# A change to a kernel

A Trainium2 kernel in raw Bass. Each change is traced through the code before it is run; then its result is given, and at the end why.

## The inputs

From the reference program:

~~~python
kernel_name = 'mk_xattn_ffn_d4_seqx_r8_c213b9'
~~~

The reference program's inputs, by name, type and shape:

~~~text
x: float32 [32, 64, 128]
ctx_1024: float32 [32, 64, 128]
_lenS2: int32 [32]
mask_BxS2_bk0: bool [32, 64]
L0_xattn_igate_w: float32 [4, 384]
L0_xattn_igate_b: float32 [4]
L0_xattn_fgate_w: float32 [4, 384]
L0_xattn_fgate_b: float32 [4]
L0_xattn_out_w: float32 [128]
L0_ffn_router_w: float32 [8, 128]
L0_ffn_w1: float32 [8, 256, 128]
L0_ffn_b1: float32 [8, 256]
L0_ffn_w2: float32 [8, 128, 256]
L0_ffn_b2: float32 [8, 128]
L1_xattn_Wq: float32 [128, 1024]
L1_xattn_Wk: float32 [128, 1024]
L1_xattn_Wv: float32 [128, 1024]
L1_xattn_Wo: float32 [1024, 128]
L1_xattn_q_norm_w: float32 [64]
L1_xattn_k_norm_w: float32 [64]
L1_ffn_gate_w: float32 [8, 128]
L1_ffn_up_w: float32 [8, 128, 128]
L1_ffn_up_b: float32 [8, 128]
L1_ffn_down_w: float32 [8, 128, 128]
L1_ffn_down_b: float32 [8, 128]
L1_ffn_sh_up_w: float32 [128, 128]
L1_ffn_sh_up_b: float32 [128]
L1_ffn_sh_down_w: float32 [128, 128]
L1_ffn_sh_down_b: float32 [128]
L2_xattn_sa_wq: float32 [128, 1024]
L2_xattn_sa_wk: float32 [128, 1024]
L2_xattn_sa_wv: float32 [128, 1024]
L2_xattn_sa_wo: float32 [1024, 128]
L2_xattn_sa_bo: float32 [128]
L2_xattn_ca_wq: float32 [128, 1024]
L2_xattn_ca_wk: float32 [128, 1024]
L2_xattn_ca_wv: float32 [128, 1024]
L2_xattn_ca_wo: float32 [1024, 128]
L2_xattn_ca_bo: float32 [128]
L2_xattn_ln1_g: float32 [128]
L2_xattn_ln1_b: float32 [128]
L2_xattn_ln2_g: float32 [128]
L2_xattn_ln2_b: float32 [128]
L2_xattn_ln3_g: float32 [128]
L2_xattn_ln3_b: float32 [128]
L2_xattn_fc1_w: float32 [128, 512]
L2_xattn_fc1_b: float32 [512]
L2_xattn_fc2_w: float32 [512, 128]
L2_xattn_fc2_b: float32 [128]
L2_ffn_ternary_weight: int32 [128, 128]
L2_ffn_bias: float32 [128]
L2_ffn_act_scale: float32 []
L3_xattn_Wq: float32 [128, 128]
L3_xattn_bq: float32 [128]
L3_xattn_Wk: float32 [128, 128]
L3_xattn_bk: float32 [128]
L3_xattn_Wv: float32 [128, 128]
L3_xattn_bv: float32 [128]
L3_xattn_Wo: float32 [128, 128]
L3_xattn_bo: float32 [128]
L3_ffn_W_in: float32 [128, 512]
L3_ffn_b_in: float32 [512]
L3_ffn_W_out: float32 [512, 128]
L3_ffn_b_out: float32 [128]
~~~

## The kernel

This version passes the check below. Parts that the changes do not touch are left out, as marked.

~~~python
from contextlib import ExitStack
import concourse.bass as bass
from concourse import mybir
F32 = mybir.dt.float32
I32 = mybir.dt.int32
U32 = mybir.dt.uint32
U8 = mybir.dt.uint8
ALU = mybir.AluOpType
ACT = mybir.ActivationFunctionType
AX = mybir.AxisListType.X
ABSMAX = bass.bass_isa.ReduceOp.absmax
P = 128
B, S, D = 32, 64, 128
T = B * S
TILES = T // P
PAIRS = TILES // 2
# ... lines 17 to 23 left out
SECTIONS = [
# ... lines 25 to 31 left out
    ("l3_wq", 128), ("l3_wk", 128), ("l3_wv", 128), ("l3_wo", 128), ("l3_qkvb", 3),
# ... lines 33 to 35 left out
ROWS = ["out_w", "sa_bo", "ca_bo", "ln1_g", "ln1_b", "ln2_g", "ln2_b", "ln3_g", "ln3_b", "fc2_b",
        "tern_b", "l3_bo", "l3_bout"]
class Stage:
    def __init__(self, index, units, before, sems, reps=PAIRS, ring=6, shift=0, banks=None):
# ... lines 40 to 73 left out
def build_program(nc, wpack, x_in, ctxT_in, rows_in, moeb_in, lens_in, mask_in, tern_in, scale_in, out,
                  layers=8):
    es = ExitStack()
    with es:
# ... lines 78 to 86 left out
        def w(name):
            a, n = wcol[name]
            return W[:, a:a + n]
        x_all = sb("x_all", [P, TILES, D])
        xT_all = sb("xT_all", [P, T])
        ctxT_all = sb("ctxT_all", [P, T])
        tok_all = sb("tok_all", [P, TILES, D])
        neg_len = sb("neg_len", [P, T])
        neg_mask = sb("neg_mask", [P, T])
        rows = sb("rows", [P, len(ROWS), D])
        moeb = sb("moeb", [9, 2, D])
        ternw = sb("ternw", [P, D])
# ... lines 99 to 101 left out
        xn = sb("xn", [P, 2, D])
        xr = sb("xr", [P, 2, D])
        st = sb("st", [P, 2, 6])
        mv = sb("mv", [P, 2, 2])
        var = sb("var", [P, 2])
        rstd = sb("rstd", [P, 2])
# ... lines 108 to 130 left out
        eps = sb("eps", [P, 1])
# ... lines 132 to 134 left out
        ybank = bank(6)[:, 0:PT].rearrange("p (u d) -> p u d", u=2)
# ... lines 136 to 138 left out
        tern_i = work[:, 11008:11008 + D].bitcast(I32)
        def row(name, n=2):
            i = ROWS.index(name)
            return rows[:, i:i + 1, :].to_broadcast([P, n, D])
        def pair(ap3, p):
            return ap3[:, bass.ds(2 * p, 2), :]
# ... lines 145 to 158 left out
        xn_ready = sem("xn_ready")
# ... lines 160 to 163 left out
        var_ready = sem("var_ready")
# ... lines 165 to 232 left out
        banks3 = {"s00": 2, "s01": 3, "s10": 0, "s11": 1, "o": 4, "qk": 5, "p00": 2, "p01": 3, "v": 4, "p10": 0,
                  "p11": 1, "o_last": 4}
        queries1, first2, second2 = [("qk", "a")], [("s00", "v"), ("s01", "v")], [("s10", "v"), ("s11", "v")]
        turned3 = [("p00", "a"), ("p01", "a"), ("v", "v"), ("p10", "a"), ("p11", "a")]
        att3.pro = stage(queries1 + first2, 1, banks=banks3)
        att3.one = stage(second2 + queries1 + turned3 + first2, 1, banks=banks3)
        att3.body = stage([("o", "v")] + second2 + queries1 + turned3 + first2, PAIRS - 2, banks=banks3)
        att3.epi = stage([("o", "v")] + second2 + turned3 + [("o_last", "v")], 1, banks=banks3)
        hid3 = stage([(f"up{c}", "a") for c in range(4)], PAIRS // 2)
        out3 = stage([])
        plan = {0: [], 1: [lstm], 2: [moe0], 3: [att1], 4: [moe1], 5: [satt, catt, ffn2], 6: [tern], 7: [att3],
                8: [hid3, out3]}
        run = [s for k in range(layers + 1) for s in plan[k]]
        weight_group = {lstm: 0, moe0: 1, att1: 2, moe1: 3}
        class Handoff:
            def __init__(self, name, n):
                self.sem, self.n = sem(name), n
            def at(self, p, k):
                return self.sem, p * self.n + k
        main = (st[:], mv[:], var[:], rstd[:])
        inner = (small[:, 0:12].rearrange("p (u n) -> p u n", u=2), small[:, 12:16].rearrange("p (u n) -> p u n", u=2),
# ... lines 254 to 260 stand in the diff
            v.drain()
# ... lines 262 to 274 stand in the diff
        for s in [first] + run:
            per = {ffn2: 2, lstm: 1}.get(s, 1)
            if s in (hid3, out3):
                per = 0
            roots[s] = (count, per)
            count += 4 if s is first else per * PAIRS
        def root(s, p, k):
            return p * roots[s][1] + (roots[s][0] + k)
        def take_root(g, s, p, k):
            take_root_of(g, root(s, p, k), main)
        def take_root_of(g, value, held):
            g.wait_ge(var_ready, value)
            _, _, var, rstd = held
            g.tensor_tensor(rstd, var, nhalf[:, 0:2], ALU.pow).then_inc(rstd_ready, 1)
        def store_normed(v, s, p):
            pass
        def turn_normed(pe, g, read=None):
            pe.wait_ge(xn_ready, g)
            pe.wait_ge(xt_stored, g)
            for u in range(2):
                ins = pe.transpose(xtbank[:, u * P:(u + 1) * P], xn[:, u, :], ident[:])
                if read and u == 0:
                    ins.then_inc(read, 1)
            ins.then_inc(xt_filled, 1)
# ... lines 299 to 304 left out
        def g_of(s, p):
            return p + PAIRS * stages_run.index(s)
# ... lines 307 to 339 left out
        normed = (xn, xr)
# ... lines 341 to 363 left out
        def first_vector(v):
            def stats(c):
                v.wait_ge(x_in_done[c // 2], 16)
                for t in range(4 * c, 4 * c + 4):
                    v.bn_stats(st16[:, t, :], x_all[:, t, :])
# ... lines 369 to 372 left out
                v.tensor_scalar(var16[:, 4 * c:4 * c + 4], mv16[:, 4 * c:4 * c + 4, 1], 1e-5, None, ALU.add) \
                    .then_inc(var_ready, 1)
            def apply(p):
# ... lines 376 to 378 left out
                for u in range(2):
                    t = 2 * p + u
                    ins = v.tensor_scalar(normed[p % 2][:, u, :], x_all[:, t, :], mv16[:, t, 0:1], rstd16[:, t:t + 1],
                                          ALU.subtract, ALU.mult)
                ins.then_inc(xn_ready, 1)
# ... lines 384 to 404 left out
            v.scalar_tensor_tensor(out=lstm_center.rearrange("p (h e) -> p h e", h=4),
                                   in0=quarter[:, :, None].to_broadcast([P, 4, 32]), scalar=-1.0 / 32,
# ... lines 407 to 409 left out
            v.tensor_scalar(lstm_ow.rearrange("p (u d) -> p u d", u=2), row("out_w"), 1.0, None, ALU.add) \
# ... lines 411 to 418 left out
            v.tensor_tensor(neg_len[:].rearrange("p (b k) -> p b k", k=S),
                            iseq[:, None, :].to_broadcast([P, B, S]),
                            lensf[:, :, None].to_broadcast([P, B, S]), ALU.is_ge)
# ... lines 422 to 431 left out
        def first_tensor(pe):
# ... lines 433 to 451 left out
            for p in range(PAIRS):
                pe.wait_ge(xn_ready, p + 1)
# ... lines 454 to 467 left out
        def lstm_tensor(pe):
# ... lines 469 to 526 left out
            for p in range(PAIRS):
# ... lines 528 to 534 left out
                if p >= 2:
                    turn_normed(pe, g_of(s, p) - 1)
        def lstm_tensor_late(pe):
            turn_normed(pe, g_of(lstm, PAIRS - 1))
        def lstm_scalar(act):
# ... lines 540 to 549 left out
            act.activation(lstm_z, rows_bank[:, PT:2 * PT], ACT.Identity, bias=w("gate_bias")[0:64, 1:2])
            act.activation(lstm_ig, rows_bank[:, 0:PT], ACT.Identity, bias=w("gate_bias")[0:64, 0:1]) \
# ... lines 552 to 556 left out
            act.activation(lstm_e, lstm_e, ACT.Ln, bias=1.0).then_inc(ln_made, 1)
# ... lines 558 to 576 left out
        def lstm_vector(v, opening):
# ... lines 578 to 604 left out
            def scale(p):
# ... lines 606 to 608 left out
                v.tensor_tensor(lstm_n[p % 2].rearrange("p (g e) -> p g e", e=32),
                                bank(s.bank(f"n{p}"))[:, 0:264].rearrange("p (g e) -> p g e", e=33)[:, :, 0:32],
                                lstm_hq[:, :, None].to_broadcast([P, 8, 32]), ALU.mult).then_inc(dve_emptied, 1)
                v.drain().then_inc(scaled.sem, 1)
            def residual(p):
                v.wait_ge(*weighted.at(p, 1))
                v.tensor_tensor(pair(x_all, p), lstm_w[p % 2], pair(x_all, p), ALU.add)
                v.drain()
                norm_stats(v, pair(x_all, p))
            def ending(p):
                v.wait_ge(xt_filled, g_of(s, p) + BUMP)
                norm_apply(v, pair(x_all, p), xn, root(s, p, 1)).then_inc(xn_ready, 1)
# ... lines 621 to 624 left out
            v.scalar_tensor_tensor(out=lstm_lf, in0=lstm_z, scalar=0.0, in1=lstm_e, op0=ALU.min, op1=ALU.subtract)
# ... lines 626 to 629 left out
            v.tensor_tensor(lstm_g, lstm_ig, lstm_cs, ALU.subtract).then_inc(g_made, 1)
# ... lines 631 to 633 left out
            for f in range(2):
                v.tensor_tensor(lstm_rhs[32:64, f, :, :, :],
                                lstm_G[32:64, P * f:P * f + P].rearrange("p (b q) -> p b q", b=2)[:, :, None, :]
                                .to_broadcast([32, 2, 4, S]),
                                neg_hsel[32:64, None, :, None].to_broadcast([32, 2, 4, S]), ALU.mult) \
# ... lines 639 to 658 left out
        def lstm_pool(g):
            s = lstm
            def queries(p):
# ... lines 662 to 664 left out
                g.tensor_tensor(lstm_q[p % 2], cols(xT_all, p)[:, None, :].to_broadcast([P, 2, PT]),
                                qmask[:, :, None].to_broadcast([P, 2, PT]), ALU.mult)
                g.drain().then_inc(staged, 1)
            def spread(p):
                g.wait_ge(g_made, 1)
                f, t = p // 4, 2 * (p % 4)
                g.tensor_tensor(lstm_lhs[0:32, 2 * p:2 * p + 2, :],
                                lstm_g[0:32, None, P * f:P * f + P].to_broadcast([32, 2, P]),
                                tsel[0:32, t:t + 2, None].to_broadcast([32, 2, P]), ALU.mult)
                g.drain().then_inc(lhs_made.sem, 1)
            def selectors(f, lo, hi):
                g.tensor_copy(lstm_lhs[64:128, 8 * f + lo:8 * f + hi, :].rearrange("p t (b k) -> p (t b) k", b=2),
                              ident[64:128, None, 64:128].to_broadcast([64, 2 * (hi - lo), S]))
                g.drain()
                g.tensor_copy(lstm_lhs[32:64, 8 * f + lo:8 * f + hi, :],
                              tsel[32:64, lo:hi, None].to_broadcast([32, hi - lo, P]))
                g.drain()
            g.wait_ge(selectors_made, 1)
            g.tensor_copy(lstm_rhs[64:128].rearrange("p f b h q -> p (f b h) q"),
                          causal[64:128, None, :].to_broadcast([64, 16, S]))
            g.drain()
            g.tensor_copy(lstm_rhs[0:32].rearrange("p f b h q -> p (f b) h q"),
                          hsel[0:32, None, :, None].to_broadcast([32, 4, 4, S]))
# ... lines 688 to 721 left out
        def moe(s):
# ... lines 723 to 726 left out
            dnw = w("m0_down").rearrange("p (c f) -> p c f", f=D)
            def tensor(pe):
# ... lines 729 to 735 left out
                def part(ring, i, p):
                    g = g_of(s, p)
                    pe.wait_ge(staged, g + 1 - PAIRS)
                    for name in ring.names:
# ... lines 740 to 758 left out
                        else:
# ... lines 760 to 762 left out
                            for u in range(2):
                                for e in range(2):
                                    for c in range(2):
                                        k = 2 * (2 * j + e) + c
                                        ins = pe.matmul(bk[:, (2 * u + e) * D:(2 * u + e + 1) * D],
# ... lines 768 to 774 left out
                        if name == "down2":
                            turn_normed(pe, g)
                        if name == "down3":
                            pe.wait_ge(*ring.emptied(i, "combT"))
                            for u in range(2):
                                ins = pe.matmul(ybank[:, u, :], combT[0:8, u * P:(u + 1) * P], moeb[0:8, 0, :],
# ... lines 781 to 788 left out
            def scalar(act):
                def part(ring, i, p):
                    for name in ring.names:
# ... lines 792 to 801 left out
                        for c in range(2):
                            ins = act.activation(hT[:, 2 * j + c, :], bank(ring.bank(name))[:, c * PT:(c + 1) * PT],
                                                 ACT.Gelu, bias=w("m0_upb")[:, 2 * j + c:2 * j + c + 1])
# ... lines 805 to 814 left out
            def sort(v, ring, i, p):
# ... lines 816 to 822 left out
                v.tensor_tensor(ds8, mx8, mx8[:, :, 0:1].to_broadcast([P, 2, 8]), ALU.subtract) \
# ... lines 824 to 828 left out
            def weigh(v, p):
# ... lines 830 to 834 left out
                v.tensor_tensor(wtop, es8[:, :, 0:2], tsum[:, :, None].to_broadcast([P, 2, 2]), ALU.mult)
# ... lines 836 to 843 left out
            def add_up(v, p):
                for u in range(2):
                    v.reduce_sum(xr[:, u, :], prod[:, u, :, :].rearrange("p e d -> p d e"), AX)
                v.drain()
                v.tensor_tensor(pair(x_all, p), xr[:], pair(x_all, p), ALU.add)
                v.drain()
                v.wait_ge(y_filled, p + yb(s))
                v.tensor_tensor(pair(x_all, p), ybank, pair(x_all, p), ALU.add)
                v.drain()
                norm_stats(v, pair(x_all, p))
            def ending(v, p):
                v.wait_ge(xt_filled, g_of(s, p) + BUMP)
                norm_apply(v, pair(x_all, p), xn, root(s, p, 1)).then_inc(xn_ready, 1)
            def vector(v):
                def combine(ring, i, p):
                    v.drain()
                    for name in ring.names[1:]:
# ... lines 861 to 870 left out
                        for u in range(2):
                            ins = v.tensor_tensor(prod[:, u, 2 * j:2 * j + 2, :], bk[:, u, :, :],
                                                  comb[:, u, 2 * j:2 * j + 2, None].to_broadcast([P, 2, D]), ALU.mult)
# ... lines 874 to 893 left out
        def moe_shared(s):
# ... lines 895 to 899 left out
            dnw = w("m1_down").rearrange("p (c f) -> p c f", f=D)
# ... lines 901 to 937 left out
            def tensor(pe, follow):
                def down(p, k, scaled):
# ... lines 940 to 943 left out
                    for u in range(2):
                        pe.matmul(ybank[:, u, :], combT4[k][0:9, u * P:(u + 1) * P], moeb[0:9, 1, :],
                                  start=True, stop=False)
                        for e in (8, 0, 1, 2, 3, 4, 5, 6, 7):
                            ins = pe.matmul(ybank[:, u, :], hidden[k][:, e, u * P:(u + 1) * P], dnw[:, e, :],
                                            start=False, stop=(e == 7))
                    ins.then_inc(y_filled, 1)
                def part(ring, i, p, k, loop=False):
# ... lines 952 to 984 left out
                    if loop or p > 1:
                        turn_normed(pe, g_of(s, p) - 1)
                    elif p == 0:
                        turn_normed(pe, g_of(s, 0))
                    if ring is s.epi:
# ... lines 990 to 992 left out
                        turn_normed(pe, g_of(s, p))
                steps1(pe, part)
            def scalar(act, follow):
                act.preload_act_table(ACT.Silu)
                def part(ring, i, p, k, loop=False):
                    act.wait_ge(banks_filled, ring.filled(i, "combT"))
                    act.activation(combT4[k], bank(ring.bank("combT"))[:, 0:PT], ACT.Copy).then_inc(act_emptied, 1)
                    for j in range(5):
                        act.wait_ge(banks_filled, ring.filled(i, f"up{j}"))
                        for c in range(2 * j, min(2 * j + 2, 9)):
                            ins = act.activation(hidden[k][:, c, :],
                                                 bank(ring.bank(f"up{j}"))[:, (c % 2) * PT:(c % 2 + 1) * PT],
                                                 ACT.Silu, bias=w("m1_upb")[:, c:c + 1])
# ... lines 1006 to 1014 left out
            def vector_steps(v):
                def sort(ring, i, p):
# ... lines 1017 to 1023 left out
                    v.tensor_tensor(ds8, mx8, mx8[:, :, 0:1].to_broadcast([P, 2, 8]), ALU.subtract) \
# ... lines 1025 to 1030 left out
                    v.tensor_tensor(chosen, iota8[:, None, 0:8].to_broadcast([P, 4, 8]),
                                    idx4[:, :, None].to_broadcast([P, 4, 8]), ALU.is_equal)
                def weigh(p):
# ... lines 1034 to 1041 left out
                    v.tensor_tensor(wtop, es8[:, :, 0:2], tsum[:, :, None].to_broadcast([P, 2, 2]), ALU.mult)
                    v.drain()
                    v.tensor_tensor(chosen, chosen, wtop4[:, :, None].to_broadcast([P, 4, 8]), ALU.mult)
                    v.drain()
                    v.tensor_tensor(comb4[:, :, :, 0:8], chosen2[:, :, 0, None, :].to_broadcast([P, 2, 4, 8]),
                                    chosen2[:, :, 1, None, :].to_broadcast([P, 2, 4, 8]), ALU.add) \
# ... lines 1048 to 1055 left out
                def sum_up(p):
                    v.wait_ge(y_filled, p + yb(s))
                    v.tensor_tensor(pair(x_all, p), ybank, pair(x_all, p), ALU.add).then_inc(y_taken.sem, 1)
                    v.drain()
                    norm_stats(v, pair(x_all, p))
                def ending(p):
                    v.wait_ge(xt_filled, g_of(s, p) + BUMP)
                    norm_apply(v, pair(x_all, p), xn, root(s, p, 1))
                    v.drain()
                    v.tensor_tensor(pair(tok_all, p), xn[:], row("sa_bo"), ALU.add).then_inc(xn_ready, 1)
# ... lines 1066 to 1077 left out
                def head():
# ... lines 1079 to 1083 left out
                    v.tensor_copy(sel, tsum[:, :, None].to_broadcast([P, 2, P]))
# ... lines 1085 to 1088 left out
                def main():
# ... lines 1090 to 1094 left out
                return head, main
# ... lines 1096 to 1115 left out
        def soft_in(v, s, i, p, u, neg, h):
            every = sm[:, u, :].rearrange("p (g k) -> p g k", k=S)
            if neg is not None:
                for half in range(2):
                    v.wait_ge(banks_filled, s.filled(i, f"s{u}{half}"))
                    v.tensor_tensor(sm[:, u, 512 * half:512 * half + 512].rearrange("p (c k) -> p c k", k=P),
                                    bank(s.bank(f"s{u}{half}")).rearrange("p (c k) -> p c k", k=P),
                                    cols(neg, p)[:, None, u * P:(u + 1) * P].to_broadcast([P, 4, P]), ALU.add) \
# ... lines 1124 to 1127 left out
                v.tensor_tensor(every, every, mxs[:, u, :, None].to_broadcast([P, 16, S]), ALU.subtract) \
# ... lines 1129 to 1135 left out
            for half in range(2):
                v.tensor_tensor(every[:, 8 * half:8 * half + 8, :],
                                bank(s.bank(f"s{u}{half}")).rearrange("p (g k) -> p g k", k=S),
                                mxs[:, u, 8 * half:8 * half + 8, None].to_broadcast([P, 8, S]), ALU.subtract) \
# ... lines 1140 to 1144 left out
        def soft_out(v, p, u, h):
# ... lines 1146 to 1151 left out
            v.tensor_tensor(every, every, rs[:, u, :, None].to_broadcast([P, 16, S]), ALU.mult) \
# ... lines 1153 to 1167 left out
        def attention(tag, s, wq, wk, wv, wo, group, neg, end):
# ... lines 1169 to 1174 left out
            wo = w(wo).rearrange("p (c f) -> p c f", f=D)
# ... lines 1176 to 1216 left out
            def make_gains(v):
# ... lines 1218 to 1222 left out
                for m in range(4):
                    ins = v.tensor_copy(head_sum[:, m, :, 2 * m:2 * m + 2], parity[:, None, :].to_broadcast([P, 2, 2]))
                ins.then_inc(gains_made, 1)
            def project(pe, ring, i, p, c):
                wt, src = (wq, xT_all) if c < 4 else (wk, ctxT_all)
                settle(pe)
                pe.wait_ge(*first_free(ring, i, f"qk{c}"))
                for j in range(2):
                    ins = pe.matmul(bank(ring.bank(f"qk{c}"))[:, j * PT:(j + 1) * PT],
                                    wt[:, 2 * (c % 4) + j, :], cols(src, p), start=True, stop=True)
# ... lines 1233 to 1295 left out
            def tensor(pe, follow):
# ... lines 1297 to 1332 left out
                def result(taken):
                    for u in range(2):
# ... lines 1335 to 1337 left out
                        for c in range(8):
                            ins = pe.matmul(ybank[:, u, :], oT[:, u, c, :], wo[:, c, :], start=(c == 0),
                                            stop=(c == 7))
                    ins.then_inc(y_filled, 1)
                def part(ring, i, p, last=True):
# ... lines 1343 to 1363 left out
                    if ring is s.body:
                        roots_spread(pe, ring, i, p + 1, 1)
                        values(pe, ring, i, p + 1)
                        turn_normed(pe, g_of(s, p), inputs_used)
                    else:
                        turn_normed(pe, g_of(s, p))
# ... lines 1370 to 1381 left out
            def head_roots_made(act, ring, i):
                act.wait_ge(banks_filled, ring.filled(i, "sums"))
                act.activation(head_roots, bank(ring.bank("sums"))[:, 0:PT], ACT.Ln, bias=eps[:, 0:1],
# ... lines 1385 to 1471 left out
        def plain_attention(tag, s, wq, wk, wv, wo, source, neg, end):
            h = {k: Handoff(f"{tag}_{k}", 2) for k in ("arg", "exp", "prob")}
            wq, wk, wv = (w(n).rearrange("p (c f) -> p c f", f=P) for n in (wq, wk, wv))
            wo = w(wo).rearrange("p (c f) -> p c f", f=D)
# ... lines 1476 to 1488 left out
            def project(pe, ring, i, p):
                pe.wait_ge(xt_stored, g_of(s, p) + 2 - PAIRS)
                for c in range(8):
                    wt, src = (wq, xT_all) if c < 4 else (wk, keys_all)
                    settle(pe)
                    pe.wait_ge(*ring.bank_free(i, f"qk{c}"))
                    for j in range(2):
                        ins = pe.matmul(bank(ring.bank(f"qk{c}"))[:, j * PT:(j + 1) * PT],
                                        wt[:, 2 * (c % 4) + j, :], cols(src, p), start=True, stop=True)
                    ins.then_inc(banks_filled, 1)
            def projected(act, ring, i):
                for c in range(8):
                    act.wait_ge(banks_filled, ring.filled(i, f"qk{c}"))
                    dst = (qT if c < 4 else kT)[:, 2 * (c % 4):2 * (c % 4) + 2, :]
                    act.activation(dst.rearrange("p c t -> p (c t)"), bank(ring.bank(f"qk{c}")), ACT.Copy) \
# ... lines 1504 to 1511 left out
            def tensor(pe, follow):
# ... lines 1513 to 1555 left out
                def result(ring, i, prefix):
                    for u in range(2):
                        settle(pe)
                        pe.wait_ge(*ring.emptied(i, f"{prefix}o{u}1"))
                        for c in range(8):
                            ins = pe.matmul(ybank[:, u, :], oT[:, u, c, :], wo[:, c, :], start=(c == 0),
                                            stop=(c == 7))
                    ins.then_inc(y_filled, 1)
                def part(ring, i, p):
# ... lines 1565 to 1590 left out
                    turn_normed(pe, g_of(s, p))
# ... lines 1592 to 1631 left out
            def vector(v, follow):
                def softmax_in(ring, i, p):
                    for u in range(2):
                        for half in range(2):
                            v.wait_ge(banks_filled, ring.filled(i, f"s{u}{half}"))
                            v.tensor_tensor(sm[:, u, 512 * half:512 * half + 512].rearrange("p (c k) -> p c k", k=P),
                                            bank(ring.bank(f"s{u}{half}")).rearrange("p (c k) -> p c k", k=P),
                                            cols(neg, p)[:, None, u * P:(u + 1) * P].to_broadcast([P, 4, P]), ALU.add) \
                                .then_inc(dve_emptied, 1)
                    v.drain()
                    for u in range(2):
                        every = sm[:, u, :].rearrange("p (g k) -> p g k", k=S)
                        v.reduce_max(mxs[:, u, :], every, AX)
                        v.drain()
                        v.tensor_tensor(every, every, mxs[:, u, :, None].to_broadcast([P, 16, S]), ALU.subtract) \
                            .then_inc(h["arg"].sem, 1)
                def part(ring, i, p):
                    v.drain()
                    softmax_in(ring, i, p)
                    soft_out(v, p, 0, h)
                    soft_out(v, p, 1, h)
                    if ring is not s.one:
                        end[0](v, s, p - 1)
                        end[1](v, s, p - 1)
                    elif hid3 in run:
                        (weight_scales if s is satt else quantise_weights)(v)
                steps2(v, part)
                v.drain()
                follow(v)
# ... lines 1661 to 1668 stand in the diff
                v.tensor_tensor(pair(x_all, p), ybank, pair(x_all, p), ALU.add)
                v.drain()
                norm_stats(v, pair(x_all, p))
            def second_part(v, s, p):
                v.wait_ge(xt_filled, g_of(s, p) + BUMP)
                norm_apply(v, pair(x_all, p), xn, root(s, p, 1)).then_inc(xn_ready, 1)
            return first_part, second_part
# ... lines 1676 to 1689 stand in the diff
                v.scalar_tensor_tensor(t[:, u, :], t[:, u, :], mv[:, u, 0:1], rows[:, ROWS.index(gain), :],
                                       ALU.subtract, ALU.mult)
        def end_decoder(gain, shift, bias):
            def first_part(v, s, p, read=None):
                v.wait_ge(y_filled, p + yb(s))
                ins = v.tensor_tensor(xr[:], ybank, pair(tok_all, p), ALU.add)
                if read:
                    ins.then_inc(read, 1)
                v.drain()
                norm_stats(v, xr)
                centred_scaled(v, xr, main, gain)
            def second_part(v, s, p):
                v.drain()
                v.wait_ge(xt_filled, g_of(s, p) + BUMP)
                v.wait_ge(rstd_ready, root(s, p, 1))
                for u in range(2):
                    ins = v.scalar_tensor_tensor(xn[:, u, :], xr[:, u, :], rstd[:, u:u + 1],
                                                 rows[:, ROWS.index(shift), :], ALU.mult, ALU.add)
                ins.then_inc(xn_ready, 1)
                if s is catt:
                    v.tensor_tensor(pair(x_all, p), pair(x_all, p), row("ln3_b"), ALU.add)
                v.drain()
                v.tensor_tensor(pair(tok_all, p), xn[:], row(bias), ALU.add)
            return first_part, second_part
# ... lines 1714 to 1716 left out
        xd = work[:, 8192:8192 + 2 * D].rearrange("p (u d) -> p u d", u=2)
# ... lines 1718 to 1730 left out
        def bias_row(pe, y, name):
            pe.matmul(y, ones[:], rows[0:1, ROWS.index(name), :], start=True, stop=False)
# ... lines 1733 to 1739 left out
        def ffn_tensor(pe):
# ... lines 1741 to 1747 left out
            def ternary(p):
                settle(pe)
                pe.wait_ge(*tern_ready.at(p, 1))
                for u in range(2):
                    bias_row(pe, tbank[:, u, :], "tern_b")
# ... lines 1753 to 1756 left out
            turn_normed(pe, g_of(s, 0))
            ffn_up(pe, 1)
            down(1)
            turn_normed(pe, outer_turn(0))
# ... lines 1761 to 1763 left out
            turn_normed(pe, outer_turn(1))
            with pe.Fori(2, PAIRS - 1) as p:
                ffn_up(pe, p + 1)
                turn_normed(pe, tern_turn(p - 2))
                ternary(p - 1)
                down(p + 1)
                turn_normed(pe, outer_turn(p))
            att3_queries(pe, att3.pro, 0, 0)
            turn_normed(pe, tern_turn(PAIRS - 3))
            ternary(PAIRS - 2)
            turn_normed(pe, outer_turn(PAIRS - 1))
            att3_scores(pe, att3.pro, 0, 0, 0)
            turn_normed(pe, tern_turn(PAIRS - 2))
            ternary(PAIRS - 1)
        def up_product(pe, s, p, weights, src):
            wv = weights.rearrange("p (c f) -> p c f", f=P)
            for j in range(2):
                pe.wait_ge(*s.bank_free(p, f"up{j}"))
                for i in range(2):
                    ins = pe.matmul(bank(s.bank(f"up{j}"))[:, i * PT:(i + 1) * PT], wv[:, 2 * j + i, :], src[:],
                                    start=True, stop=True)
                ins.then_inc(banks_filled, 1)
        def down_product(pe, weights, hidden, y=None):
            y = ybank if y is None else y
            wv = weights.rearrange("p (c f) -> p c f", f=D)
# ... lines 1789 to 1795 left out
        def ffn_scalar(act):
            s = ffn2
            def hidden(p):
                for j in range(2):
                    act.wait_ge(banks_filled, s.filled(p, f"up{j}"))
                    for i in range(2):
                        ins = act.activation(ffn_hT[:, 2 * j + i, :], bank(s.bank(f"up{j}"))[:, i * PT:(i + 1) * PT],
                                             ACT.Gelu, bias=w("fc1b")[:, 2 * j + i:2 * j + i + 1])
                    ins.then_inc(act_emptied, 1)
            def store_rounded(p):
                act.wait_ge(xt_filled, outer_turn(p) + BUMP)
                act.activation(tz, xtbank, ACT.Identity, bias=actscale[:, 2:3], scale=actscale[:, 1:2]) \
# ... lines 1808 to 1828 left out
        def ffn_vector(v):
            s = ffn2
            def product_added(p):
                v.wait_ge(y_filled, p + yb(s))
                v.tensor_tensor(xd, ybank, pair(tok_all, p), ALU.add).then_inc(y_read.sem, 1)
                v.drain()
                norm_stats(v, xd, inner)
                centred_scaled(v, xd, inner, "ln3_g")
            def stream_added(p):
                v.drain()
                v.wait_ge(rstd_ready, inner_root(p))
                for u in range(2):
                    here = x_all[:, bass.ds(2 * p + u, 1), :]
                    v.scalar_tensor_tensor(here, xd[:, u:u + 1, :], inner[3][:, u:u + 1], here, ALU.mult, ALU.add)
                v.drain()
                norm_stats(v, pair(x_all, p))
            def outer(p):
                v.wait_ge(xt_filled, outer_turn(p) - 1 + BUMP)
                norm_apply(v, pair(x_all, p), xn, outer_root(p)).then_inc(xn_ready, 1)
            def clipped(p):
                v.wait_ge(xt_stored, outer_turn(p) + 1)
                v.tensor_scalar(tz, tz, ROUND, -127.0, ALU.subtract, ALU.max)
                v.drain()
                v.tensor_scalar(tz, tz, 127.0, actscale[:, 0:1], ALU.min, ALU.mult).then_inc(tern_ready.sem, 1)
            def ternary_added(p):
                v.drain()
                v.wait_ge(*tern_filled.at(p, 1))
                v.tensor_tensor(pair(x_all, p), tbank, pair(x_all, p), ALU.add)
                v.drain()
                norm_stats(v, pair(x_all, p), third)
            def last_norm(p):
                v.wait_ge(xt_filled, tern_turn(p) - 1 + BUMP)
                norm_apply(v, pair(x_all, p), xn, tern_root(p), third).then_inc(xn_ready, 1)
# ... lines 1862 to 1882 left out
            v.tensor_copy(vx[:, :, 16:18], parity[:, None, :].to_broadcast([P, 32, 2]))
# ... lines 1884 to 1889 left out
        def ffn_pool(g):
            take_root_of(g, inner_root(0), inner)
            take_root_of(g, outer_root(0), main)
            with g.Fori(1, PAIRS) as p:
                take_root_of(g, inner_root(p), inner)
                take_root_of(g, outer_root(p), main)
# ... lines 1896 to 1905 left out
        o3T = work[:, 1792:2048]
# ... lines 1907 to 1910 left out
        end3 = end_residual("l3_bout")
# ... lines 1912 to 1958 left out
        def att3_tensor(pe):
            s = att3
            def heads(ring, i, p, name):
                settle(pe)
                pe.wait_ge(*h3["values"].at(p, 1))
                settle(pe)
                pe.wait_ge(*att3_free(ring, i, name))
                settle(pe)
                for u in range(2):
                    for hp in range(8):
                        for b in range(2):
                            a = (8 * u + hp) * 18
                            ins = pe.matmul(bank(ring.bank(name))[b * S:(b + 1) * S, a:a + 18],
                                            pT[:, u, hp, b * S:(b + 1) * S], vx5[:, u, b, hp, :],
                                            start=True, stop=True)
                ins.then_inc(banks_filled, 1)
            def heads_turned(ring, i, source):
                settle(pe)
                pe.wait_ge(*ring.emptied(i, source))
                for u in range(2):
                    ins = pe.transpose(obank[:, u * P:(u + 1) * P], o3[:, u, :], ident[:])
                ins.then_inc(turned_filled.sem, 1)
            def result(p):
# ... lines 1982 to 1988 stand in the diff
                pe.wait_ge(staged, g_of(s, p) + 1 - PAIRS)
                settle(pe)
                pe.wait_ge(*att3_free(ring, i, "v"))
                settle(pe)
                for c in range(4):
                    for half in range(2):
                        ins = pe.matmul(bank(ring.bank("v"))[half * S:(half + 1) * S, c * D:(c + 1) * D],
                                        cs[:, c * S:(c + 1) * S], w("l3_wv"), start=True, stop=True)
                ins.then_inc(banks_filled, 1)
            def part(ring, i, p, turn):
                if ring is s.body:
                    pe.wait_ge(*ring.emptied_before(i, "p11"))
                elif ring is s.epi:
                    pe.wait_ge(*s.body.emptied(PAIRS - 3, "p11"))
                if ring is not s.one:
                    heads(ring, i, p - 1, "o")
                att3_scores(pe, ring, i, p, 1)
                if ring is not s.one:
                    heads_turned(ring, i, "o")
                if ring is not s.epi:
                    settle(pe)
                    att3_queries(pe, ring, i, p + 1)
                settle(pe)
                att3_probs_turned(pe, ring, i, p, 0)
                if ring is not s.one:
                    result(p - 1)
                if turn:
                    settle(pe)
                    turn_normed(pe, g_of(s, p) - 1)
                settle(pe)
                values(ring, i, p)
                if ring is s.one:
                    turn_normed(pe, g_of(s, p))
                settle(pe)
                att3_probs_turned(pe, ring, i, p, 1, inputs_used)
                if ring is not s.epi:
# ... lines 2025 to 2033 stand in the diff
            part(s.body, 0, 1, False)
            with pe.Fori(2, PAIRS - 1) as p:
                part(s.body, p - 1, p, True)
            part(s.epi, 0, PAIRS - 1, True)
        def att3_queries_taken(act, ring, i):
            act.wait_ge(banks_filled, ring.filled(i, "qk"))
            bk = bank(ring.bank("qk"))
            act.activation(q3, bk[:, 0:PT], ACT.Identity, bias=w("l3_qkvb")[:, 0:1])
            act.activation(k3, bk[:, PT:2 * PT], ACT.Identity, bias=w("l3_qkvb")[:, 1:2]) \
                .then_inc(act_emptied, 1)
        def att3_scalar(act):
            s = att3
            def heads_taken(p):
                act.wait_ge(*turned_filled.at(p, 1))
                act.activation(o3T, obank, ACT.Identity, bias=w("l3_qkvb")[:, 2:3]).then_inc(turned_taken.sem, 1)
            def part(ring, i, p, turn):
                soft_exp(act, p, 0, 8.0 ** -0.5, h3)
                if ring is not s.one:
                    heads_taken(p - 1)
                if ring is not s.epi:
                    att3_queries_taken(act, ring, i)
                store_probs(act, ring, i, 0)
                soft_exp(act, p, 1, 8.0 ** -0.5, h3)
                if turn:
# ... lines 2058 to 2063 left out
                    heads_taken(p)
            part(s.one, 0, 0, False)
            part(s.body, 0, 1, False)
            with act.Fori(2, PAIRS - 1) as p:
                part(s.body, p - 1, p, True)
            part(s.epi, 0, PAIRS - 1, True)
        def att3_pool(g, ring, i):
            g.wait_ge(*ring.emptied(i, "qk"))
            for u in range(2):
                g.tensor_tensor(kx[:, 2 * u:2 * u + 2, :, :],
                                k3[:, u * P:(u + 1) * P].rearrange("p (b k) -> p b k", b=2)[:, :, None, :]
                                .to_broadcast([P, 2, 8, S]),
                                headmask8[:, None, :, None].to_broadcast([P, 2, 8, S]), ALU.mult) \
                    .then_inc(h3["spread"].sem, 1)
        def att3_vector(v):
            s = att3
            def divided(ring, i, name):
                v.wait_ge(banks_filled, ring.filled(i, name))
                heads = bank(ring.bank(name))[:, 0:288].rearrange("p (g n) -> p g n", n=18)
                v.reciprocal(rs3, heads[:, :, 16:18])
                v.drain()
                v.tensor_tensor(o3.rearrange("p u (c a e) -> p (u c) a e", a=2, e=8),
# ... lines 2086 to 2092 stand in the diff
                                parity[:, None, :, None].to_broadcast([P, 32, 2, 8]), ALU.mult) \
                    .then_inc(dve_emptied, 1)
                v.drain().then_inc(h3["values"].sem, 1)
            def part(ahead, j, ring, i, p, turn):
                v.drain()
                soft_in(v, ahead, j, p, 0, None, h3)
                divided(ring, i, "o")
                if turn:
# ... lines 2101 to 2106 stand in the diff
            with v.Fori(2, PAIRS - 1) as p:
                part(s.body, p - 2, s.body, p - 1, p, True)
            part(s.body, PAIRS - 3, s.epi, 0, PAIRS - 1, True)
# ... lines 2110 to 2115 stand in the diff
        wsc = w("m0_up")[:, 0:1536]
        q_ready = Handoff("q_ready", 1) if layers == 8 else None
        hq_ready = Handoff("hq_ready", 1) if layers == 8 else None
        amax_asked = sem("amax_asked")
        amax_given = sem("amax_given")
        LAST = PAIRS * (len(run) - 1)
        def round16(v, ap, src, sc):
            v.tensor_scalar(ap, src, sc, ROUND, ALU.mult, ALU.add)
            v.drain()
            return v.tensor_scalar(ap, ap, ROUND, -32768.0, ALU.subtract, ALU.max)
        def hid3_tensor(pe):
            s = hid3
            turn_normed(pe, LAST)
            wv = w("l3_in").rearrange("p (c f) -> p c f", f=P)
            for d in range(PAIRS // 2):
                pe.wait_ge(q_ready.sem, d + 1)
                for c in range(4):
                    pe.wait_ge(*s.bank_free(d, f"up{c}"))
                    pe.matmul(bank(s.bank(f"up{c}")), wv[:, c, :], xT_all[:, 2 * PT * d:2 * PT * d + 2 * PT],
                              start=True, stop=True).then_inc(banks_filled, 1)
        def hid3_scalar(act):
            s = hid3
            act.preload_act_table(ACT.Gelu)
            store_turned(act, LAST, PAIRS - 1)
            for d in range(PAIRS // 2):
                for c in range(4):
                    act.wait_ge(banks_filled, s.filled(d, f"up{c}"))
                    act.activation(hid[:, c, 2 * PT * d:2 * PT * d + 2 * PT], bank(s.bank(f"up{c}")), ACT.Gelu,
                                   bias=w("l3_inb")[:, c:c + 1]).then_inc(act_emptied, 1)
# ... lines 2145 to 2157 left out
        def quantise_weights(v):
            wo4 = w("l3_out").rearrange("p (c f) -> p c f", f=D)
# ... lines 2160 to 2163 left out
            scales(v, amax[:, 4:8], amax[:, 8:12], amax[:, 12:16], 127.0)
            v.tensor_scalar(w("l3_in"), w("l3_in"), ROUND, None, ALU.add)
            for c in range(4):
                v.tensor_scalar(wo4[:, c, :], wo4[:, c, :], amax[:, 8 + c:9 + c], ROUND, ALU.mult, ALU.add)
            v.drain()
            v.tensor_scalar(w("l3_in"), w("l3_in"), ROUND, -128.0, ALU.subtract, ALU.max)
            v.tensor_scalar(w("l3_out"), w("l3_out"), ROUND, -128.0, ALU.subtract, ALU.max)
            v.drain()
            for c in range(4):
                v.tensor_scalar(wo4[:, c, :], wo4[:, c, :], 127.0, amax[:, 12 + c:13 + c], ALU.min, ALU.mult)
            v.tensor_scalar(w("l3_in"), w("l3_in"), 127.0, None, ALU.min)
            v.drain()
            v.tensor_tensor(w("l3_in"), w("l3_in"), inv, ALU.mult)
        def columns_max(g):
            g.wait_ge(weights_in[4], 16)
            g.partition_all_reduce(wsc[:, 0:512], w("l3_in"), P, ABSMAX).then_inc(amax_given, 1)
        def hid3_vector(v):
            s = hid3
            early = T - PT
            v.wait_ge(xt_stored, LAST)
            v.tensor_reduce(amax[:, 4:5], xT_all[:, 0:early], AX, ALU.max, apply_absolute_value=True)
            v.wait_ge(xt_stored, LAST + 1)
# ... lines 2186 to 2191 stand in the diff
                part = xT_all[:, 2 * PT * d:2 * PT * d + 2 * PT]
                round16(v, part, part, amax[:, 2:3])
                v.drain()
                v.tensor_scalar(part, part, 32767.0, amax[:, 3:4], ALU.min, ALU.mult).then_inc(q_ready.sem, 1)
            def maxima(d):
                for c in range(4):
                    v.wait_ge(*s.emptied(d, f"up{c}"))
                    v.tensor_reduce(small[:, 4 * d + c:4 * d + c + 1], hid[:, c, 2 * PT * d:2 * PT * d + 2 * PT], AX,
                                    ALU.max, apply_absolute_value=True)
            quantised(0)
            quantised(1)
            for d in range(PAIRS // 2):
                maxima(d)
                if d + 2 < PAIRS // 2:
                    quantised(d + 2)
            v.drain()
            v.tensor_reduce(amax[:, 0:1], small[:, 0:16], AX, ALU.max).then_inc(amax_asked, 1)
            v.wait_ge(amax_given, 3)
            scales(v, amax[:, 1:2], amax[:, 2:3], amax[:, 3:4], 32767.0)
        def hid3_pool(g):
            g.wait_ge(amax_asked, 1)
            g.partition_all_reduce(amax[:, 1:2], amax[:, 0:1], P, ABSMAX).then_inc(amax_given, 1)
# ... lines 2214 to 2222 left out
        def out3_tensor(pe):
            wv = w("l3_out").rearrange("p (c f) -> p c f", f=D)
            for u in range(2):
                pe.wait_ge(hq_ready.sem, u + 1)
                for c in range(4):
                    ins = pe.matmul(ybank[:, u, :], hqs[0][:, c, u * P:(u + 1) * P], wv[:, c, :], start=(c == 0),
                                    stop=(c == 3))
            ins.then_inc(y_filled, 1)
            for p in range(1, PAIRS):
                pe.wait_ge(hq_ready.sem, p + 2)
                down_product(pe, w("l3_out"), hqs[p % 2], (ybank, xtbank.rearrange("p (u d) -> p u d", u=2))[p % 2])
        def out3_vector(v):
# ... lines 2235 to 2240 left out
            def rounding(p):
                v.wait_ge(*hq_scaled.at(p - 1, 1))
                v.tensor_scalar(hqs[p % 2], hid[:, :, PT * p:PT * p + PT], ROUND, ROUND, ALU.add, ALU.subtract)
                v.drain()
                v.tensor_scalar(hqs[p % 2], hqs[p % 2], -32768.0, 32767.0, ALU.max, ALU.min).then_inc(hq_ready.sem, 1)
            def output(p):
                v.wait_ge(y_filled, p + yb(s))
                y = (ybank, xtbank.rearrange("p (u d) -> p u d", u=2))[p % 2]
                v.scalar_tensor_tensor(pair(x_all, p), y, amax[:, 3:4], pair(x_all, p), ALU.mult, ALU.add) \
# ... lines 2250 to 2307 left out
        def _(sp):
            for i in range(2):
                sp.dma_start(x_all[:, 8 * i:8 * i + 8, :],
# ... lines 2311 to 2325 left out
            if layers < 8:
                sp.wait_ge(xn_ready, PAIRS * len(stages_run))
                sp.dma_start(out.rearrange("(t p) d -> p t d", p=P), x_all[:]).then_inc(out_stored, 16)
                sp.wait_ge(out_stored, 16)
            else:
                with sp.Fori(0, PAIRS) as p:
                    sp.wait_ge(out_ready, p + 1)
                    sp.dma_start(out[bass.ds(PT * p, PT), :].rearrange("(u p) d -> p u d", p=P),
                                 pair(x_all, p)).then_inc(out_stored, 16)
                sp.wait_ge(out_stored, 16 * PAIRS)
        @block.gpsimd
        def _(g):
            def first_root(c):
                g.wait_ge(var_ready, c + 1)
# ... lines 2340 to 2470 left out
        def _(v):
            v.memset(parity[:], 0.0)
            v.memset(eps[:], 1e-5)
# ... lines 2474 to 2508 left out
def pack(i):
# ... lines 2510 to 2514 left out
    parts = {
# ... lines 2516 to 2535 left out
        "l3_wo": a["L3_xattn_Wo"].T, "l3_qkvb": np.stack([a["L3_xattn_bq"], a["L3_xattn_bk"], a["L3_xattn_bv"]], axis=1),
        "l3_in": a["L3_ffn_W_in"], "l3_inb": a["L3_ffn_b_in"].reshape(4, P).T, "l3_out": chunks(a["L3_ffn_W_out"], 4),
    }
    rows = {"out_w": "L0_xattn_out_w", "sa_bo": "L2_xattn_sa_bo", "ca_bo": "L2_xattn_ca_bo", "fc2_b": "L2_xattn_fc2_b",
            "tern_b": "L2_ffn_bias", "l3_bo": "L3_xattn_bo", "l3_bout": "L3_ffn_b_out"}
    for k in "123":
        rows[f"ln{k}_g"], rows[f"ln{k}_b"] = f"L2_xattn_ln{k}_g", f"L2_xattn_ln{k}_b"
    moeb = np.zeros((9, 2, D), np.float32)
# ... lines 2544 to 2546 left out
    ctx = a["ctx_1024"].reshape(T, D)
    return {
        "wpack": np.concatenate([parts[n] for n, _ in SECTIONS], axis=1),
        "x_in": a["x"].reshape(T, D), "ctxT_in": ctx.T,
# ... lines 2551 to 2555 left out
def kernel(**inputs):
# ... lines 2557 to 2562 left out
    out = nc.dram_tensor("out", (T, D), F32, kind="ExternalOutput").ap()
    build_program(nc, *aps, out, layers=LAYERS)
    r = run_bass_kernel_spmd(nc, [arrays], core_ids=[0])
    return r.results[0]["out"].reshape(B, S, D)
~~~

## The check

Each version is built for the chip and then run in the instruction-level simulator with its race detector on. The run must end, and the outputs must be finite and agree with the reference within bounds. A version can fail by a data race, a semaphore race, a deadlock, NaN or inf, wrong values, a read of memory that it has not written, or a refusal by the build. The simulator fills memory that was never written with NaN and refuses most reads of bytes that still belong to an earlier tile.

## Change 1, to the kernel above

~~~diff
--- before.py
+++ after.py
@@ -254,7 +254,7 @@
                  small[:, 16:18], small[:, 18:20])
         third = (small[:, 64:76].rearrange("p (u n) -> p u n", u=2), small[:, 76:80].rearrange("p (u n) -> p u n", u=2),
                  small[:, 80:82], small[:, 82:84])
-        def norm_stats(v, src, held=main):
+        def norm_stats(v, src, held=main, shared=False):
             st, mv, var, _ = held
             for u in range(2):
                 v.bn_stats(st[:, u, :], src[:, u, :])
@@ -262,13 +262,16 @@
             for u in range(2):
                 v.bn_aggr(mv[:, u, :], st[:, u, :])
             v.drain()
-            v.tensor_scalar(var, mv[:, :, 1], 1e-5, None, ALU.add).then_inc(var_ready, 1)
+            if shared:
+                v.tensor_tensor(var, mv[:, :, 1], eps[:].to_broadcast([P, 2]), ALU.add).then_inc(var_ready, 1)
+            else:
+                v.tensor_scalar(var, mv[:, :, 1], 1e-5, None, ALU.add).then_inc(var_ready, 1)
         def norm_apply(v, src, dst, value, held=main):
             _, mv, _, rstd = held
             v.wait_ge(rstd_ready, value)
             for u in range(2):
-                ins = v.tensor_scalar(dst[:, u, :], src[:, u, :], mv[:, u, 0:1], rstd[:, u:u + 1],
-                                      ALU.subtract, ALU.mult)
+                ins = v.scalar_tensor_tensor(dst[:, u, :], src[:, u, :], mv[:, u, 0:1],
+                                             rstd[:, u:u + 1].to_broadcast([P, D]), ALU.subtract, ALU.mult)
             return ins
         roots = {}
         count = 0
@@ -1661,8 +1664,6 @@
                 end[0](v, s, PAIRS - 1, y_read.sem if s is catt else None)
                 end[1](v, s, PAIRS - 1)
             return tensor, scalar, vector, None, (tensor_head, scalar_head, None)
-        def keep_stream(v, p, bias):
-            v.tensor_tensor(pair(x_all, p), xr[:], row(bias), ALU.add)
         def end_in_place():
             def first_part(v, s, p):
                 v.wait_ge(y_filled, p + yb(s))
@@ -1676,14 +1677,15 @@
         def end_residual(bias):
             def first_part(v, s, p):
                 v.wait_ge(y_filled, p + yb(s))
-                v.tensor_tensor(xr[:], ybank, pair(x_all, p), ALU.add)
-                v.drain()
-                keep_stream(v, p, bias)
-                norm_stats(v, xr)
+                v.tensor_tensor(pair(x_all, p), ybank, pair(x_all, p), ALU.add)
+                v.drain()
+                norm_stats(v, pair(x_all, p), shared=True)
             def second_part(v, s, p):
                 v.wait_ge(xt_filled, g_of(s, p) + BUMP)
-                norm_apply(v, xr, xn, root(s, p, 1)).then_inc(xn_ready, 1)
-            return first_part, second_part
+                norm_apply(v, pair(x_all, p), xn, root(s, p, 1)).then_inc(xn_ready, 1)
+            def third_part(v, p):
+                v.tensor_tensor(pair(x_all, p), pair(x_all, p), row(bias), ALU.add)
+            return first_part, second_part, third_part
         def centred_scaled(v, t, held, gain):
             _, mv, _, _ = held
             for u in range(2):
@@ -1982,7 +1984,8 @@
                 settle(pe)
                 pe.wait_ge(*turned_taken.at(p, 1))
                 for u in range(2):
-                    ins = pe.matmul(ybank[:, u, :], o3T[:, u * P:(u + 1) * P], w("l3_wo"), start=True, stop=True)
+                    bias_row(pe, ybank[:, u, :], "l3_bo")
+                    ins = pe.matmul(ybank[:, u, :], o3T[:, u * P:(u + 1) * P], w("l3_wo"), start=False, stop=True)
                 ins.then_inc(y_filled, 1)
             def values(ring, i, p):
                 settle(pe)
@@ -2025,9 +2028,9 @@
                     settle(pe)
                     att3_scores(pe, ring, i, p + 1, 0)
                 else:
-                    turn_normed(pe, g_of(s, p))
                     pe.wait_ge(*ring.emptied(i, "p11"))
                     heads(ring, i, p, "o_last")
+                    turn_normed(pe, g_of(s, p))
                     heads_turned(ring, i, "o_last")
                     result(p)
             part(s.one, 0, 0, False)
@@ -2086,7 +2089,6 @@
                                 heads[:, :, 0:16].rearrange("p g (a e) -> p g a e", a=2),
                                 rs3[:, :, :, None].to_broadcast([P, 16, 2, 8]), ALU.mult).then_inc(dve_emptied, 1)
             def values(ring, i, p):
-                v.tensor_tensor(pair(x_all, p), pair(x_all, p), row("l3_bo"), ALU.add)
                 v.wait_ge(banks_filled, ring.filled(i, "v"))
                 v.tensor_tensor(vx[:, :, 0:16].rearrange("p g (a e) -> p g a e", a=2),
                                 bank(ring.bank("v")).rearrange("p (g a e) -> p g a e", a=2, e=8),
@@ -2101,6 +2103,8 @@
                     end3[1](v, s, p - 2)
                 soft_in(v, ring, i, p, 1, None, h3)
                 end3[0](v, s, p - 1)
+                if turn:
+                    end3[2](v, p - 2)
                 values(ring, i, p)
             values(s.one, 0, 0)
             part(s.one, 0, s.body, 0, 1, False)
@@ -2110,6 +2114,7 @@
             end3[1](v, s, PAIRS - 2)
             divided(s.epi, 0, "o_last")
             end3[0](v, s, PAIRS - 1)
+            end3[2](v, PAIRS - 2)
             end3[1](v, s, PAIRS - 1)
         hid = work[:, 0:4 * T].rearrange("p (c t) -> p c t", c=4)
         hqs = [work[:, 4 * T + 1024 * k:4 * T + 1024 * k + 4 * PT].rearrange("p (c t) -> p c t", c=4) for k in range(2)]
@@ -2186,6 +2191,7 @@
             v.tensor_reduce(amax[:, 5:6], xT_all[:, early:T], AX, ALU.max, apply_absolute_value=True)
             v.drain()
             v.tensor_reduce(amax[:, 0:1], amax[:, 4:6], AX, ALU.max).then_inc(amax_asked, 1)
+            end3[2](v, PAIRS - 1)
             v.wait_ge(amax_given, 2)
             scales(v, amax[:, 1:2], amax[:, 2:3], amax[:, 3:4], 32767.0)
             def quantised(d):
~~~

### Trace

1. The diff, hunk by hunk.
 - `norm_stats` gains `shared`. When it is true, `var` comes from a `tensor_tensor` with `eps[:].to_broadcast([P, 2])`. Both branches increment `var_ready` by 1.
 - `norm_apply` becomes `scalar_tensor_tensor`, with `rstd` as a step-0 stream.
 - `keep_stream` is removed.
 - `end_residual` works in place on `pair(x_all, p)`, not through `xr`. It gains `third_part`, which adds `row(bias)`.
 - Attention-3 `result` starts each `ybank` half with `bias_row(..., "l3_bo")`, and the second matmul uses `start=False`.
 - In the PE epilogue, `turn_normed(pe, g_of(s, p))` moves after the p11 wait and `heads(... "o_last")`.
 - `values` on Vector loses its `l3_bo` add.
 - `end3[2]` calls are added in `part` (when `turn`), in the epilogue and in `hid3_vector`.

2. Is the new `var` legal and defined? `v.memset(eps[:], 1e-5)` is issued on Vector in the opening, and many drains precede attention 3. Output and inputs are [P,2] fp32 in SBUF, all starting at partition 0. `mv` is written by `bn_aggr`, followed by `v.drain()`. The sum is the same 1e-5 addition and `.then_inc(var_ready, 1)` is kept, so the `root` values do not change. This closes.

3. Does the new `norm_apply` compute the same thing? The positional order out, in0, scalar, in1, op0, op1 matches the one in `centred_scaled`. The result is (src - mv) * rstd. In1 is [P,1] broadcast to [P,D], the width of `src[:, u, :]`. Could `rstd` be stale? It is written on GpSimd, and `v.wait_ge(rstd_ready, value)` precedes both instructions. `mv` was drained in `norm_stats`. The Trainium skill's page on VectorE warns of a hang for two SBUF inputs in different start quadrants; here x_all, xn, mv and rstd all start at partition 0, so that case does not arise. The Vector/GpSimd shared port only costs time. The `ins` of u=1 is returned and carries `xn_ready` as before.

4. Can `rstd` be overwritten early? GpSimd writes it only after the next `var_ready`. That increment comes at the end of the next `norm_stats`, behind two drains that follow the `norm_apply`. At epilogue: `end3[1](6)`, `divided`, `end3[0](7)`, then GpSimd. Closed by the drains in `norm_stats`.

5. Trips on Vector, PAIRS = 8.
 - p=1, turn False: `end3[0](0)`, with no second or third part.
 - p=2: `end3[1](0)`, `end3[0](1)`, `end3[2](0)`.
 - p=5: `end3[1](3)`, `end3[0](4)`, `end3[2](3)`.
 - p=7: `end3[1](5)`, `end3[0](6)`, `end3[2](5)`.
 - Tail: `end3[1](6)`, `divided`, `end3[0](7)`, `end3[2](6)`, `end3[1](7)`.
 - `hid3_vector`: `end3[2](7)`.
 Pairs 0 to 7 each get each part once, and the third always follows the second. No bias is missed or doubled.

6. Same-engine hazards on `x_all`. `end3[0](q)` writes pair q, then `v.drain()` before `bn_stats`. `end3[1](q)` reads it a part later. `end3[2](q)` writes it after the drains inside `end3[0](q+1)`. For pair 7, `end3[1](7)` reads, and the `v.drain()` after the two `tensor_reduce` calls in `hid3_vector` precedes `end3[2](v, PAIRS - 1)`. In the tail, `end3[2](6)` touches pair 6 and `end3[1](7)` reads pair 7, so they are disjoint. The next reader is `output`, much later, behind many drains. The store waits on `out_ready`. No other engine touches `x_all` meanwhile in the printed lines. This closes.

7. Values. Before: x + l3_bo + attention was normalised, and the stream kept that sum + l3_bout. After: ybank = l3_bo + attention, x_all += ybank, normalised, then l3_bout is added. The algebra is equal. Rounding in fp32 moves by last bits, which the later quantisers could turn into a rare single step; small beside a bound.

8. PSUM accumulation in `ybank`. u=0: bias with start=True, then product with start=False; next u=1: bias with start=True, then product. The second start clears the bank's written bits, but the u=0 group is already complete and its data stays. u=1's product finds its own bits set and adds. By the Trainium skill's PSUM page this is safe because the groups are not open together. The bias product is ones times `rows[0:1, ...]`, K=1, the form that `ternary` uses. `l3_bo` is entry 11 of ROWS and `bias_row` is defined earlier. Is `ones` alive? It is written `ones[:]`, as own tensors are, unlike views such as `o3T`; its declaration is left out. `ternary(PAIRS - 1)` reads it after attention-3 scores have begun.

9. Can the bias matmul hit `ybank` while Vector still reads it? It stands after `pe.wait_ge(*turned_taken.at(p, 1))`. That needs `heads_turned`, which needs `divided` of pair p, and Vector issues that after `end3[0](p-1)` and its drains. The bias sits behind the same wait as the old first write. Closed.

10. The moved turn: does it deadlock? `LAST` = 8*(11-1) = 80 is the turn of att3 pair 7, so with `g_of(att3, 7)` = 79 the moved turn is that of pair 6. It needs `end3[1](6)`. Vector reaches that after `values(7)`, and it needs only the turn of pair 5 and the root of pair 6, both fed by earlier PE work: `turn_normed(g-1)` and `result(6)`. `heads` "o_last" needs `h3["values"]` for pair 7, signalled before `end3[1](6)`, and a free bank 4. Vector's `divided("o_last")` comes after `end3[1](6)`, which does not need the moved turn. `end3[1](7)` does need it, but follows `end3[0](7)`, hence `result(7)`, after the turn on PE. No cycle here.

11. ScalarE side: the p11 wait now precedes the turn of pair 6. If ScalarE stored turn 6 before storing p11, this would lock. Those lines (2058 to 2063) are left out. PE's old order was p11 transposes then turn 6. The visible end is `heads_taken(p)`, and new PE order still turns pair 6 before `heads_turned`, which suits a store just before `heads_taken`. The printed lines show no cycle.

12. Does `heads` lose an ordering it had through the turn's `xn_ready` wait? It reads pT (ScalarE, via the p11 wait) and vx (Vector, via the `values` handoff), and bank 4 is guarded by `att3_free`. All are its own waits. `heads_turned` follows the turn directly now; if `obank` and `xtbank` shared a bank, ScalarE's store could overlap it. Their declarations are left out, and the old order had no ScalarE wait after the turn either. Not shown as a fault.

13. Removed code: the `l3_bo` add in `values` carried no semaphore, and `keep_stream` had no printed other user. A three-part tuple still serves `end[0]` and `end[1]`.

14. Weighing: no certain fault is found. The riskiest new access is the late in-place write of pair p-2 by `end3[2]`, closed by the drains in `end3[0](p-1)`. The residual risk is the moved turn against the hidden ScalarE order. The forecast is that it passes.

Verdict before the run: it passes the check (chance of passing: 86 in 100).

### Result

The version passed the check. It also gave the right result on a Trainium2 chip.

## Why change 1 passed

A near version failed with a data race:

~~~text
RaceCondition: Single-core race (core 0)
WRITE(x_all) without proper synchronization with prior op READ(x_all) which is DVE instruction #1658, but this WRITE is only synchronized with DVE instructions through #1656.
Prior Instruction I-2677 : DVE TensorScalarPtr out=[dt.float32@xn_set:[[256, 128], [1, 128]]] in=[dt.float32@x_all_set:R[DVE_tmp_2684][[2048, 128], [1, 128]], dt.float32@mv_set:[[4, 128], [1, 1]], dt.float32@rstd_set:[[2, 128], [0, 128]]] op0=AluOpType.subtract reverse0=False op1=AluOpType.mult reverse1=False apply_transpose=False is_tensor_scalar_addr=False is_scalar_tensor_tensor=True is_tensor_tensor_scan=False negate_second_output=False 
[cut]
~~~

From that version to this one:

~~~diff
--- before.py
+++ after.py
@@ -1684,6 +1684,7 @@
                 v.wait_ge(xt_filled, g_of(s, p) + BUMP)
                 norm_apply(v, pair(x_all, p), xn, root(s, p, 1)).then_inc(xn_ready, 1)
+            def third_part(v, p):
                 v.tensor_tensor(pair(x_all, p), pair(x_all, p), row(bias), ALU.add)
-            return first_part, second_part
+            return first_part, second_part, third_part
         def centred_scaled(v, t, held, gain):
             _, mv, _, _ = held
@@ -2103,4 +2104,6 @@
                 soft_in(v, ring, i, p, 1, None, h3)
                 end3[0](v, s, p - 1)
+                if turn:
+                    end3[2](v, p - 2)
                 values(ring, i, p)
             values(s.one, 0, 0)
@@ -2112,4 +2115,5 @@
             divided(s.epi, 0, "o_last")
             end3[0](v, s, PAIRS - 1)
+            end3[2](v, PAIRS - 2)
             end3[1](v, s, PAIRS - 1)
         hid = work[:, 0:4 * T].rearrange("p (c t) -> p c t", c=4)
@@ -2188,4 +2192,5 @@
             v.drain()
             v.tensor_reduce(amax[:, 0:1], amax[:, 4:6], AX, ALU.max).then_inc(amax_asked, 1)
+            end3[2](v, PAIRS - 1)
             v.wait_ge(amax_given, 2)
             scales(v, amax[:, 1:2], amax[:, 2:3], amax[:, 3:4], 32767.0)
~~~

The easiest place to break is the in-place update of `x_all`. `norm_apply` now reads `pair(x_all, p)` and `third_part` later writes the same bytes with `v.tensor_tensor(pair(x_all, p), pair(x_all, p), row(bias), ALU.add)`, both on Vector. The rule is that issue order alone does not order dependent accesses on that engine: the Trainium skill's VectorE page states it for a read after a write, and the message shows that the checker also applies it to a write after a read.

The near version put that add directly behind `norm_apply(v, pair(x_all, p), xn, root(s, p, 1)).then_inc(xn_ready, 1)`. Its message names the read, a scalar_tensor_tensor from `x_all` to `xn` with `mv` and `rstd`, as instruction #1658, while the write was synchronized only through #1656.

Here the add for pair p-2 follows `end3[0](v, s, p - 1)`, whose `v.drain()` calls stand after the read. Pair `PAIRS - 2` follows `end3[0](v, s, PAIRS - 1)`. Pair `PAIRS - 1` follows the `v.drain()` before `v.tensor_reduce(amax[:, 0:1], amax[:, 4:6], AX, ALU.max)` in `hid3_vector`. The former `end_residual` had no such pair: `keep_stream` wrote `x_all` before the statistics, and `norm_apply` read `xr`.

The trace in hindsight. The forecast was right. Step 6 decided it: it found the drains between each `norm_apply` read and its `third_part` write, the very pair in the near version's message. Step 5's count holds: third parts 0 to 5 in `part`, 6 in the tail, 7 in `hid3_vector`. One remark in step 12 is false: the old order did have a ScalarE wait after the turn, `pe.wait_ge(*ring.emptied(i, "p11"))`, since `turned3` lists p11 as emptied by "a", and the change moves the turn behind it. The other steps hold against the printed lines. Step 11 rested on left-out ScalarE lines, step 12 on left-out bank declarations and step 8 on the left-out declaration of `ones`; the pass settles these for the checker, and the chip gave the right result. The rounding in step 7 stayed within bounds.

To carry over. When a Vector normalisation is changed to read a buffer in place and a later Vector instruction overwrites that buffer, find the wait or explicit drain that orders that write after that read for every loop trip, the epilogue and the last pair.
